# A change to a kernel

A Trainium2 kernel in raw Bass. Each change is traced through the code before it is run; then its result is given, and at the end why.

## The inputs

From the reference program:

~~~python
kernel_name = 'mk_adj_resnorm_d4_adj_r2_5aa681'
~~~

The reference program's inputs, by name, type and shape:

~~~text
x: float32 [16, 512, 128]
adj: float32 [16, 512, 512]
L0_gnn_weight: float32 [128, 128]
L0_gnn_bias: float32 [128]
L1_gnn_W1: float32 [5, 128, 256]
L1_gnn_b1: float32 [5, 256]
L1_gnn_W2: float32 [5, 256, 128]
L1_gnn_b2: float32 [5, 128]
L1_gnn_fusion_w: float32 [5]
L2_gnn_W_w: float32 [128, 128]
L2_gnn_W_b: float32 [128]
L2_gnn_a_w: float32 [256]
L2_gnn_a_b: float32 [1]
L3_gnn_w_se: float32 [3, 128]
L3_gnn_b_se: float32 [3]
L3_gnn_conv1_w: float32 [128, 128, 1]
L3_gnn_bn1_g: float32 [128]
L3_gnn_bn1_b: float32 [128]
L3_gnn_bn1_m: float32 [128]
L3_gnn_bn1_v: float32 [128]
L3_gnn_conv2_w: float32 [128, 128, 17]
L3_gnn_bn2_g: float32 [128]
L3_gnn_bn2_b: float32 [128]
L3_gnn_bn2_m: float32 [128]
L3_gnn_bn2_v: float32 [128]
L3_gnn_w_msg: float32 [128, 128]
L3_gnn_b_msg: float32 [128]
L3_gnn_w_ih: float32 [384, 256]
L3_gnn_b_ih: float32 [384]
L3_gnn_w_hh: float32 [384, 128]
L3_gnn_b_hh: float32 [384]
~~~

## The kernel

This version passes the check below. Parts that the changes do not touch are left out, as marked.

~~~python
import concourse.bass as bass
from concourse import mybir
from contextlib import ExitStack
B, N, D = 16, 512, 128
NC = N // 128
HID = 256
GROUPS = [[(0, 25)], [(0, 9)], [(0, 1), (9, 15)], [(6, 9), (12, 15)], [(3, 6), (9, 12)]]
NG = len(GROUPS)
NODES = 25
PT, PJ = 3, 5
NT = PT + 1
R = PJ * NODES
SUB = 15
NU = R + (NG - 1) * PJ * SUB
SPAN = [(g[0][0], g[-1][1]) for g in GROUPS]
TAPS = 17
PAD = TAPS // 2
EVEN, ODD = TAPS // 2 + 1, TAPS // 2
HALF = N // 2
# ... lines 20 to 25 left out
A1, A2, WB, G1, BB1, M1, V1, G2, BB2, M2, V2, BIH, BHH, HB = 0, 1, 2, 3, 4, 5, 6, 7, 8, 9, 10, 11, 14, 17
NROWS = HB + NG * HID // 128
# ... lines 28 to 31 left out
def network_kernel(nc, a, out):
# ... lines 33 to 36 left out
    X = mybir.AxisListType.X
    ctx = ExitStack()
    with ctx:
# ... lines 40 to 45 left out
        def f(ap):
            return ap.bitcast(f32)
# ... lines 48 to 50 left out
        bank = low + [pair[:, 0, :], pair[:, 1, :], ctx.enter_context(nc.psum_tensor("bank7", [128, 512], f32))]
# ... lines 52 to 55 left out
        AG_BANK = bank[5]
# ... lines 57 to 59 left out
        ident = sb("ident", [128, 128])
        ones = sb("ones", [128, 128])
# ... lines 62 to 71 left out
        msg_bias = sb("msg_bias", [64, NC, D], f32r)
        ones_r = sb("ones_r", [64, 128], f32r)
        cols = sb("cols", [128, NROWS])
        bn_scale = sb("bn_scale", [128, 2])
# ... lines 76 to 79 left out
        adj_nat = [sb(f"adj_nat{i}", [128, NC, N]) for i in range(2)]
        x_nat = [sb(f"x_nat{i}", [128, NC, D]) for i in range(2)]
# ... lines 82 to 86 left out
        x_hi = sb("x_hi", [128, NC, D], f32r)
        x_lo = sb("x_lo", [128, NC, D], f32r)
        x1 = sb("x1", [128, NC, D])
        x2 = sb("x2", [128, NC, D])
        y3 = sb("y3", [128, NC, D])
        agg_sb = sb("agg_sb", [128, N])
# ... lines 93 to 96 left out
        x3 = sb("x3", [128, NC, D])
        st = [sb(f"st{i}", [128, NC, 6]) for i in range(4)]
        mv = [sb(f"mv{i}", [128, NC, 2]) for i in range(4)]
        ve = [sb(f"ve{i}", [128, NC]) for i in range(4)]
        rs = [sb(f"rs{i}", [128, NC]) for i in range(4)]
        aT = [sb(f"aT{i}", [128, NC, N]) for i in range(2)]
        first = ExitStack()
# ... lines 104 to 112 stand in the diff
        nat_c2 = xt[0][:, :, :, :].rearrange("p j c d -> p (j c d)")[:, 0:D * TAPS].rearrange("p (i k) -> p i k", k=TAPS)
        nat_sum = xt[1][:, :, :, :].rearrange("p j c d -> p (j c d)")[:, 0:D * ODD].rearrange("p (i k) -> p i k", k=ODD)
        aPT = [early(f"aPT{i}", [128, NC, R]) for i in range(2)]
        TTs = early("TTs", [128, PT, R])
        xP = early("xP", [128, PT, D])
        x1P = early("x1P", [128, PT, D])
        A5 = early("A5", [128, NT, NG, R])
        U = A5[:, 0:PT].rearrange("p t g n -> p t (g n)")[:, :, 0:NU]
        nadjT = early("nadjT", [128, NT, NG, R])
        U0 = early("U0", [128, NG, NODES])
        hT0 = early("hT0", [128, 2 * NG, NODES])
        red0 = early("red0", [128, D])
        hw1 = early("hw1", [128, NG, HID])
        hw2 = early("hw2", [128, NG, 2, D])
# ... lines 127 to 134 left out
        nat_se = early("nat_se", [128, 128])
        nat_c1 = early("nat_c1", [128, 128])
        abc = early("abc", [128, 2, 128])
        msg_bias_f = early("msg_bias_f", [64, NC, D])
        vrows = early("vrows", [32, 128])
        fw = early("fw", [128, 4, NG])
# ... lines 141 to 143 left out
        deg = early("deg", [128, 4, NT * NG])
# ... lines 145 to 147 left out
        mvP = early("mvP", [128, PT, 2])
        veP = early("veP", [128, PT])
        rsP = early("rsP", [128, PT])
# ... lines 151 to 172 left out
        base = sb("base", [128, 2, HALF])
# ... lines 174 to 182 left out
        def hold(eng, s, count):
            if not (isinstance(count, int) and count <= 0):
                eng.wait_ge(s, count)
                eng.nop(nofuse=True)
        def over_graphs(eng, step):
            end = B - 3
            def fixed(b):
                step(lambda k: b + k, lambda k: 16 * ((b + k) // 2 + 1), b % 2, lambda k: b + k,
                     lambda k: 0 <= b + k < B, 16 * b)
            for b in range(0, 1):
                fixed(b)
            with eng.Fori(1, end, 2) as b:
                v = [eng.snap(b + k) for k in range(0, 5)]
                d = [eng.snap(b * 8 + k) for k in (8, 24, 40)]
                o = [eng.snap(b * 16 + k) for k in (0, 16)]
                for h in range(2):
                    step(lambda k, h=h: v[h + k], lambda k, h=h: d[(h + k + 1) // 2], (1 + h) % 2,
                         lambda k, h=h: b + (h + k), lambda k: True, o[h])
            for b in range(end, B + 1):
                fixed(b)
        def three(pe, o, lh, ll, rh, rl, start, stop):
            nc.tensor.matmul(o, lh, rh, start=start, stop=False)
            nc.tensor.matmul(o, lh, rl, start=False, stop=False)
            return nc.tensor.matmul(o, ll, rh, start=False, stop=stop)
        def ch(c):
            return slice(c * 128, (c + 1) * 128)
        def bc(ap, n):
            return ap.unsqueeze(1).to_broadcast([ap.shape[0], n, ap.shape[-1]])
        def spread(ap, n):
            return ap.unsqueeze(2).to_broadcast([ap.shape[0], ap.shape[-1], n])
# ... lines 213 to 216 left out
        x_in, adj_in, f_in = sems("x_in", 2), sems("adj_in", 2), sems("f_in", 2)
        fused_out = sem("fused_out")
        pe_aT, ac_aT, dv_aTlo = sems("pe_aT", NC), sems("ac_aT", NC), sems("dv_aTlo", NC)
        ac_xhi, dv_xlo, po_xb = sem("ac_xhi"), sem("dv_xlo"), sem("po_xb")
        pe_agg1, ac_agg1, pe_out0, dv_y1 = sem("pe_agg1"), sem("ac_agg1"), sem("pe_out0"), sem("dv_y1")
        dv_st, dv_mv, dv_ve, po_rs = sems("dv_st", 4), sems("dv_mv", 4), sems("dv_ve", 4), sems("po_rs", 4)
# ... lines 223 to 227 left out
        pe_out2, dv_q0, dv_q1, dv_dq, dv_y3, dv_x3 = [sem(n) for n in (
            "pe_out2", "dv_q0", "dv_q1", "dv_dq", "dv_y3", "dv_x3")]
        before = []
        def ready(names):
# ... lines 232 to 239 stand in the diff
        q_wps, q_whi, q_wlo = ready("q_wps q_whi q_wlo")
        q_fuse, q_fe, q_own, q_x1c, q_nP, q_aThi = ready("q_fuse q_fe q_own q_x1c q_nP q_aThi")
        q_aP, q_aPT, q_TT, q_TTs, q_o = ready("q_aP q_aPT q_TT q_TTs q_o")
        q_xPb, q_rsP = ready("q_xPb q_rsP")
        q_A1, q_A5, q_dg1, q_dg2, q_dgz, q_dgp, q_dgi, q_B, q_BT, q_nT = ready("q_A1 q_A5 q_dg1 q_dg2 q_dgz q_dgp q_dgi q_B q_BT q_nT")
        q_U0, q_U0s, q_hid0, q_S0, q_S0s, q_o0 = ready("q_U0 q_U0s q_hid0 q_S0 q_S0s q_o0")
        q_U, q_Us, q_hid, q_hT, q_S2, q_S2s, q_o2, q_ob, q_fu = ready("q_U q_Us q_hid q_hT q_S2 q_S2s q_o2 q_ob q_fu")
        blocks = ([nat_w1[:, :], nat_ww[:, 1, :], nat_se[:, :]], [nat_se[:, :], nat_c1[:, :]]
                  + [nat_ih[:, g, h, :] for g in range(3) for h in range(2)] + [nat_hh[:, g, :] for g in range(3)]
# ... lines 249 to 255 stand in the diff
            if i < TAPS:
                return TAP + 2 * (i - EVEN) + 1
            return TAP + TAPS - 1 if i == TAPS + EVEN - 1 else SUMTAP + i - TAPS
        with nc.Block() as block:
            @block.sync
# ... lines 261 to 272 stand in the diff
                    sp.dma_start(xt[t][:, :, :, :].rearrange("p j c d -> p j (c d)"),
# ... lines 274 to 285 stand in the diff
                x_tile(1)
                x_tile(2)
                for j in range(PJ):
# ... lines 289 to 299 left out
                for row in (0, 32):
                    for c in range(NC):
                        sp.dma_start(msg_bias_f[row:row + 1, c, :], a["L3_gnn_b_msg"].unsqueeze(0)).then_inc(q_mbf, 16)
            @block.gpsimd
# ... lines 304 to 314 stand in the diff
                g.memset(msg_bias_f[:, :, :], 0.0).then_inc(q_zero, 1)
                pool.wait_ge(q_ident, 1)
                pool.wait_ge(q_zero, 2)
# ... lines 318 to 340 left out
            def _(act):
# ... lines 342 to 351 left out
                def copy_rows(t):
                    act.wait_ge(q_aP, t + 1)
                    if t > 1:
                        act.wait_ge(q_TT, t - 1)
                    s.activation(aPT[t % 2][:, :, :], bank[4 if t == 0 else 7][:, 0:NC * R].rearrange(
# ... lines 357 to 363 stand in the diff
                def relu_hidden(gi):
                    for h in range(2):
# ... lines 366 to 368 left out
                        lo, hi = SPAN[gi]
# ... lines 370 to 378 left out
                def round_weights(k):
                    act.wait_ge(q_wps, k + 2)
                    w_bank = W_BANK[k + 1]
                    if k < 0:
                        s.activation(wseT[:, :], w_bank[:, 256:259], ACT.Identity)
                        s.activation(plainT[:, :, 0:D], w_bank[:, 0:256].rearrange("p (a b) -> p a b", a=2),
                                     ACT.Identity).then_inc(q_whi, 1)
                    else:
                        s.activation(w_hi[:, 4 * k:4 * k + 4, :], w_bank[:, :].rearrange("p (a b) -> p a b", a=4),
                                     ACT.Identity).then_inc(q_whi, 1)
                act.wait_ge(x_in[0], 16)
                s.activation(x_hi[:, :, :], x_nat[0][:, :, :], ACT.Identity).then_inc(ac_xhi, 1)
# ... lines 391 to 452 stand in the diff
            def _(dve):
# ... lines 454 to 457 left out
                def degrees(rows_, lo, hi, k):
                    d = deg[0:rows_, :, lo:hi]
                    dve.wait_ge(q_A5, k)
                    v.tensor_scalar(d[:, 1], d[:, 3], 0.0, None, ALU.is_equal).then_inc(q_dg1, 1)
                    dve.wait_ge(q_dg1, k)
                    v.tensor_tensor(d[:, 0], d[:, 3], d[:, 1], ALU.add).then_inc(q_dg2, 1)
                    v.tensor_scalar(d[:, 1], d[:, 1], -1.0, 1.0, ALU.mult, ALU.add).then_inc(q_dgz, 1)
                def inverse_degrees(rows_, lo, hi, k):
                    dve.wait_ge(q_dgz, k)
                    dve.wait_ge(q_dgp, k)
# ... lines 468 to 473 stand in the diff
                                    spread(deg[0:R, 3, NG * t:NG * t + 4], R), ALU.mult).then_inc(q_nT, 1)
                def rest_of_weights(k):
                    if k >= 0:
                        dve.wait_ge(q_whi, k + 2)
                        v.tensor_tensor(w_lo[:, 4 * k:4 * k + 4, :], W_BANK[k + 1][:, :].rearrange("p (a b) -> p a b", a=4),
                                        f(w_hi[:, 4 * k:4 * k + 4, :]), ALU.subtract).then_inc(q_wlo, 1)
# ... lines 480 to 506 left out
                v.memset(CM, 0.0).then_inc(q_mask, 1)
                dve.wait_ge(q_mask, 1)
                for gi, spans in enumerate(GROUPS):
# ... lines 510 to 546 stand in the diff
                                ALU.add).then_inc(dv_y1, 1)
                hold(dve, dv_y1, 1)
                first_statistics(0, lambda c: x1[:, c, :])
# ... lines 550 to 560 stand in the diff
                for c in range(1, NC):
# ... lines 562 to 577 stand in the diff
                dve.wait_ge(q_fe, 1)
                v.reduce_sum(fmx[:, 1:2], fw[:, 2, :], X).then_inc(q_fuse, 1)
                dve.wait_ge(q_fuse, 3)
# ... lines 581 to 584 left out
                v.scalar_tensor_tensor(hb2[0:R, :, :], hb2[0:R, :, :], -1.0, spread(wm[0:R, :], D), ALU.mult,
                                       ALU.mult).then_inc(q_fuse, 1)
                dve.wait_ge(q_fuse, 6)
                v.reduce_sum(hsum[0:R, :], hb2[0:R, :, :].rearrange("p g d -> p d g"), X).then_inc(q_fuse, 1)
# ... lines 589 to 594 stand in the diff
                v.tensor_tensor(c12[:, 0:1], c12[:, 0:1], ab_col[:, :], ALU.add)
# ... lines 596 to 599 left out
                dve.wait_ge(q_ww, 16 * 3)
# ... lines 601 to 609 stand in the diff
                for gi in range(NG):
                    o = bank[4][0:NODES, ch(gi)] if gi < 4 else bank[6][0:NODES, 0:D]
# ... lines 612 to 622 left out
                hold(dve, dv_st[1], 1)
# ... lines 624 to 631 stand in the diff
                hold(dve, dv_x2, 1)
# ... lines 633 to 637 left out
                for c in range(NC):
                    hold(dve, ac_xs[c], 1)
                    v.scalar_tensor_tensor(x_lo[:, c, 1:D], x2[:, c, 1:D], pef[:, 1, c:c + 1], f(x_hi[:, c, 1:D]),
                                           ALU.mult, ALU.subtract).then_inc(dv_xs[c], 1)
# ... lines 642 to 647 stand in the diff
                v.tensor_tensor(bn_bias[:, :], cols[:, M1:M2 + 1:M2 - M1], bn_scale[:, :], ALU.mult).then_inc(q_bns, 1)
                dve.wait_ge(q_bns, 2)
                v.tensor_tensor(bn_bias[:, :], cols[:, BB1:BB2 + 1:BB2 - BB1], bn_bias[:, :], ALU.subtract)
# ... lines 651 to 653 left out
                v.tensor_scalar(gate_bias[:, 2:3], cols[:, BHH + 2:BHH + 3], 0.5, None, ALU.mult).then_inc(q_gb, 1)
# ... lines 655 to 667 stand in the diff
                                ALU.add).then_inc(q_nP, 1)
                hold(dve, q_nP, 1)
                for t in range(PT):
# ... lines 671 to 673 left out
                for t in range(PT):
                    last = v.bn_aggr(mvP[0:R, t, :], stP[0:R, t, :])
# ... lines 676 to 681 stand in the diff
                                pef[:, 0, :].rearrange("p (b c) -> p b c", b=2), ALU.mult).then_inc(dv_q0, 1)
# ... lines 683 to 687 left out
                for c in range(NC):
# ... lines 689 to 725 stand in the diff
            @block.tensor
            def _(pe):
# ... lines 728 to 734 stand in the diff
                    last.then_inc(q_aP, 1)
                def block_rows(t):
                    pe.wait_ge(q_B, t + 1)
                    if t == 0:
                        for gi in range(NG):
                            last = t_.transpose(bank[6][0:NODES, NODES * gi:NODES * (gi + 1)],
                                                A5[0:NODES, 0, gi, 0:NODES], ident[0:NODES, 0:NODES])
                    else:
                        for mc in (t - 1, 3):
                            pe.wait_ge(ac_aT[mc], 1)
                        for gi in range(NG):
                            o = bank[t - 1][0:R, R * gi:R * (gi + 1)] if gi < 4 else bank[3][0:R, R * (t - 1):R * t]
                            last = t_.transpose(o, A5[0:R, t, gi, :], ident[0:R, 0:R])
                    last.then_inc(q_BT, 1)
                def own_sums(t, graphs):
                    pe.wait_ge(q_aPT, t + 1)
# ... lines 751 to 758 stand in the diff
                    pe.wait_ge(q_TTs, t + 1)
                    return t_.matmul(bank[7][0:R, ch(t)], TTs[:, t, :], w0[:, :], start=True, stop=True)
                def hidden(gi):
                    pe.wait_ge(q_Us, PT)
                    lo, hi = SPAN[gi]
# ... lines 764 to 789 left out
                def transpose_weights(k):
                    for i, w in enumerate(blocks[0] if k < 0 else blocks[1][4 * k:4 * k + 4]):
                        last = t_.transpose(W_BANK[k + 1][:, ch(i)], w, ident[:, :])
                    last.then_inc(q_wps, 1)
                def transpose_second(mc):
                    if mc > 1:
                        pe.wait_ge(dv_aTlo[mc - 2], 2)
                    for c in range(NC):
                        last = t_.transpose(AT_BANK[mc % 2][:, ch(c)], adj_nat[1][:, c, ch(mc)], ident[:, :])
                    last.then_inc(pe_aT[mc], 1)
# ... lines 800 to 804 left out
                pe.wait_ge(adj_in[0], 16)
                for mc in range(NC):
# ... lines 807 to 826 stand in the diff
                    last = t_.matmul(AG_BANK[:, ch(c)], agg_sb[:, ch(c)], w0[:, :], start=True, stop=True)
# ... lines 828 to 839 stand in the diff
                for j in range(2):
# ... lines 841 to 855 stand in the diff
                    o = bank[5][0:NODES, ch(gi)] if gi < 4 else bank[6][0:NODES, 0:D]
# ... lines 857 to 875 stand in the diff
                    pe.wait_ge(dv_xs[mc], 1)
# ... lines 877 to 907 stand in the diff
                for t in range(PT):
                    t_.matmul(bank[2 + t][:, 0:R], x1P[0:R, t, :], nadjT[0:R, t + 1, 0, :], start=True, stop=True)
# ... lines 910 to 926 stand in the diff
                pe.wait_ge(q_mb, 3)
                pe.wait_ge(q_wlo, NW // 4)
# ... lines 929 to 1468 left out
~~~

## The check

Each version is built for the chip and then run in the instruction-level simulator with its race detector on. The run must end, and the outputs must be finite and agree with the reference within bounds. A version can fail by a data race, a semaphore race, a deadlock, NaN or inf, wrong values, a read of memory that it has not written, or a refusal by the build. The simulator fills memory that was never written with NaN and refuses most reads of bytes that still belong to an earlier tile. The race detector takes semaphore waits and drains, with what follows from them, as order. Queue order serves between TensorE's matmuls and transposes, except in the row-tile case below; on another engine it does not order a compute instruction's write after an earlier compute instruction's read, whatever the distance. It also counts as data races, when nothing orders them, two engines on one PSUM bank and 32-partition quadrant, reads included; two matmuls from different row tiles of one tiling mode into one bank and quadrant; and two Pool instructions in which different Q7 cores both read or both write the same 16 partitions, the cores being counted from each operand's start partition. A wait on an engine's compute instruction covers its earlier compute instructions. Most reads of SBUF or PSUM bytes last written under another tensor's name are refused, padding included.

## Change 1, to the kernel above

~~~diff
--- before.py
+++ after.py
@@ -104,9 +104,11 @@
         def early(name, shape, dt=f32):
             return first.enter_context(nc.sbuf_tensor(name, shape, dt))
         flat1 = adj_nat[1][:, :, :].rearrange("p c m -> p (c m)")
-        A0 = flat1[:, 0:NT * R].rearrange("p (t n) -> p t n", t=NT)
-        CM = flat1[:, 512:512 + NG * R].rearrange("p (g n) -> p g n", g=NG)
-        GM = flat1[:, 1152:1152 + NG * R].rearrange("p (g n) -> p g n", g=NG)
+        CM = flat1[:, 0:NG * R].rearrange("p (g n) -> p g n", g=NG)
+        GM = flat1[:, 640:640 + NG * R].rearrange("p (g n) -> p g n", g=NG)
+        BD = flat1[:, 1280:1280 + R]
+        EY = flat1[:, 1408:1408 + NODES]
+        AB = flat1[:, 1440:1440 + NT * NODES].rearrange("p (t n) -> p t n", t=NT)
         adjP = aT[1][:, 0:PT, :]
         S0, tmp0 = prod[:, 0], prod[:, 1]
         xt = [early(f"xt{i}", [128, PJ, NC, D]) for i in range(PT)]
@@ -232,8 +234,8 @@
             made = [nc.alloc_semaphore(name=name) for name in names.split()]
             before.extend(made)
             return made
-        q_zero, q_ident, q_mask, q_mt, q_gm, q_unit = ready("q_zero q_ident q_mask q_mt q_gm q_unit")
-        q_cst, q_cst2, q_row, q_blk, q_adjP, q_xP, q_h, q_ww, q_wt, q_wc2, q_mbf = ready("q_cst q_cst2 q_row q_blk q_adjP q_xP q_h q_ww q_wt q_wc2 q_mbf")
+        q_zero, q_ident, q_bd, q_mask, q_mt, q_gm, q_unit = ready("q_zero q_ident q_bd q_mask q_mt q_gm q_unit")
+        q_cst, q_cst2, q_row, q_adjP, q_xP, q_h, q_ww, q_wt, q_wc2, q_mbf = ready("q_cst q_cst2 q_row q_adjP q_xP q_h q_ww q_wt q_wc2 q_mbf")
         q_xr = ready("q_xr0 q_xr1 q_xr2")
         q_cols, q_colsb, q_bnv, q_bnr, q_bns, q_sc1, q_sc2, q_sum = ready("q_cols q_colsb q_bnv q_bnr q_bns q_sc1 q_sc2 q_sum")
         q_abc, q_v, q_vsb, q_c12, q_gb, q_mb = ready("q_abc q_v q_vsb q_c12 q_gb q_mb")
@@ -249,7 +251,8 @@
                   + [nat_c2[:, :, k] for k in range(TAPS)] + [nat_sum[:, :, k] for k in range(ODD)])
         W_BANK = [bank[i] for i in (4, 1, 4, 6, 5, 0, 1, 6, 5, 0)]
         TT_BANK = [bank[4], bank[7], bank[0]]
-        LATE = [[4], [5], [6, 7], [8], []]
+        LATE = [[2], [3], [4, 5], [6, 7], [8]]
+        LATE_AT = [[2], [3], [], [], []]
         def tapblk(i):
             if i < EVEN:
                 return TAP + 2 * i
@@ -261,12 +264,7 @@
             def _(sp):
                 sp.dma_start(x_nat[0][:, :, :], x_v[0]).then_inc(x_in[0], 16)
                 sp.dma_start(adj_nat[0][:, :, :], adj_v[0]).then_inc(adj_in[0], 16)
-                sp.wait_ge(q_zero, 1)
                 rows = a["adj"][1:B].rearrange("(t j) n m -> j n t m", j=PJ)
-                sp.dma_start(A0[0:NODES, 0, 0:NODES], a["adj"][0, 0:NODES, 0:NODES]).then_inc(q_blk, 16)
-                for j in range(PJ):
-                    sp.dma_start(A0[NODES * j:NODES * (j + 1), 1:NT, NODES * j:NODES * (j + 1)],
-                                 rows[j, 0:NODES, :, 0:NODES]).then_inc(q_blk, 16)
                 for j in range(PJ):
                     sp.dma_start(adjP[NODES * j:NODES * (j + 1), :, :], rows[j, 0:NODES]).then_inc(q_adjP, 16)
                 def x_tile(t):
@@ -274,12 +272,13 @@
                                  a["x"][1 + PJ * t:1 + PJ * (t + 1)].rearrange("j (p c) d -> p j (c d)", p=128)).then_inc(q_xr[t], 16)
                 x_tile(0)
                 sp.dma_start(hw1[:, :, :], a["L1_gnn_W1"].rearrange("g i h -> i g h")).then_inc(q_h, 16)
-                sp.dma_start(hw2[:, :, :, :], a["L1_gnn_W2"].rearrange("g (h p) o -> p g h o", h=2)).then_inc(q_h, 16)
                 for dst, src in ((fw[:, 0, :], a["L1_gnn_fusion_w"].partition_broadcast(128)),
                                  (hb2[:, :, :], a["L1_gnn_b2"].partition_broadcast(128)),
                                  (ab_col[:, :], a["L2_gnn_a_b"].partition_broadcast(128)),
                                  (se_bias[:, :], a["L3_gnn_b_se"].partition_broadcast(128))):
                     sp.dma_start(dst, src).then_inc(q_cst2, 16)
+                sp.dma_start(hw2[:, :, :, :], a["L1_gnn_W2"].rearrange("g (h p) o -> p g h o", h=2)).then_inc(q_h, 16)
+                sp.wait_ge(q_zero, 1)
                 sp.dma_start(nat_ww[:, 0, :], a["L2_gnn_W_w"]).then_inc(q_ww, 16)
                 sp.dma_start(nat_ww[:, 1, :], a["L3_gnn_w_msg"]).then_inc(q_ww, 16)
                 sp.dma_start(nat_se[0:3, :], a["L3_gnn_w_se"]).then_inc(q_ww, 16)
@@ -304,11 +303,17 @@
             def _(pool):
                 g = nc.gpsimd
                 g.memset(ident[:, :], 0.0)
-                g.memset(nat_se[:, :], 0.0)
-                g.memset(A0, 0.0).then_inc(q_zero, 1)
+                g.memset(BD, 1.0)
+                g.memset(nat_se[:, :], 0.0).then_inc(q_zero, 1)
                 pool.wait_ge(q_zero, 1)
                 g.affine_select(out=ident[:, :], in_=ident[:, :], compare_op=ALU.not_equal, fill=1.0, base=0,
                                 pattern=[[-1, 128]], channel_multiplier=1).then_inc(q_ident, 1)
+                BD3 = BD[0:R].rearrange("p (j n) -> p j n", j=PJ)
+                g.affine_select(out=BD3, in_=BD3, compare_op=ALU.is_ge, fill=0.0, base=0,
+                                pattern=[[-NODES, PJ], [0, NODES]], channel_multiplier=1).then_inc(q_bd, 1)
+                pool.wait_ge(q_bd, 1)
+                g.affine_select(out=BD3, in_=BD3, compare_op=ALU.is_ge, fill=0.0, base=NODES - 1,
+                                pattern=[[NODES, PJ], [0, NODES]], channel_multiplier=-1).then_inc(q_bd, 1)
                 for tile_, value in ((neg_half[:, :], -0.5), (ones[:, :], 1.0), (f(ones_r[:, :]), 1.0), (c1[:, :, :], 0.0),
                                      (plainT[:, 0, D:DX], 0.0), (f(G[:, :, :, :]), 0.0)):
                     g.memset(tile_, value)
@@ -357,7 +362,10 @@
                         "p (c r) -> p c r", c=NC), ACT.Identity).then_inc(q_aPT, 1)
                 def copy_sums(t):
                     act.wait_ge(q_TT, t + 1)
-                    s.activation(TTs[:, t, :], TT_BANK[t][:, 0:R], ACT.Identity).then_inc(q_TTs, 1)
+                    s.activation(TTs[:, t, 0:R - NODES].rearrange("p (j n) -> p j n", n=NODES),
+                                 TT_BANK[t][:, 0:(PJ - 1) * R].rearrange("p (j n) -> p j n", n=R)[:, :, 0:NODES], ACT.Identity)
+                    s.activation(TTs[:, t, R - NODES:R], TT_BANK[t][:, (PJ - 1) * R - NODES:(PJ - 1) * R], ACT.Identity
+                                 ).then_inc(q_TTs, 1)
                 def copy_u(t):
                     act.wait_ge(q_U, t + 1)
                     s.activation(U[:, t, :], bank[2 + t][:, 0:NU], ACT.Identity).then_inc(q_Us, 1)
@@ -391,62 +399,60 @@
                 for mc in range(NC):
                     act.wait_ge(pe_aT[mc], 1)
                     s.activation(aT_hi[:, mc, :], bank[mc][:, :], ACT.Identity).then_inc(q_aThi, 1)
+                act.wait_ge(q_cols, 1)
+                s.activation(cols[:, :], bank[7][:, 0:NROWS], ACT.Identity).then_inc(q_colsb, 1)
+                act.wait_ge(pe_agg1, 1)
+                s.activation(agg_sb[:, :], AG_BANK[:, :], ACT.Identity).then_inc(ac_agg1, 1)
                 copy_rows(0)
                 copy_rows(1)
-                act.wait_ge(pe_agg1, 1)
-                s.activation(agg_sb[:, :], AG_BANK[:, :], ACT.Identity).then_inc(ac_agg1, 1)
-                act.wait_ge(q_cols, 1)
-                s.activation(cols[:, :], bank[7][:, 0:NROWS], ACT.Identity).then_inc(q_colsb, 1)
-                for mc in range(NC):
+                for mc in (2, 0, 1, 3):
                     act.wait_ge(dv_aTlo[mc], 1)
                     s.activation(aT[0][:, mc, :], bank[mc][:, :], ACT.Identity).then_inc(ac_aT[mc], 1)
-                copy_rows(2)
                 act.wait_ge(q_U0, 1)
                 s.activation(U0[:, :, :], bank[6][:, 0:R].rearrange("p (g n) -> p g n", g=NG), ACT.Identity).then_inc(q_U0s, 1)
                 copy_sums(0)
+                copy_rows(2)
+                act.wait_ge(q_fuse, 2)
+                s.activation(fw[:, 2, :], fw[:, 1, :], ACT.Exp).then_inc(q_fe, 1)
                 act.wait_ge(q_v, 1)
                 s.activation(v12[:, :, :], bank[7][:, 128:384].rearrange("p (a b) -> p a b", a=2),
                              ACT.Identity).then_inc(q_vsb, 1)
-                act.wait_ge(q_fuse, 2)
-                s.activation(fw[:, 2, :], fw[:, 1, :], ACT.Exp).then_inc(q_fe, 1)
                 act.wait_ge(q_S0, 1)
                 s.activation(S0[0:NODES, 0:4, :], bank[5][0:NODES, :].rearrange("p (g d) -> p g d", g=4), ACT.Identity)
                 s.activation(S0[0:NODES, 4, :], bank[6][0:NODES, 0:D], ACT.Identity).then_inc(q_S0s, 1)
+                copy_sums(1)
+                round_weights(-1)
                 act.wait_ge(dv_f, 1)
                 s.activation(pef[:, 1, :], ef[:, 1, :], ACT.Exp, bias=c12[:, 1:2]).then_inc(ac_pf, 1)
                 hold(act, ac_pf, 1)
                 for c in range(NC):
                     s.activation(x_hi[:, c, 1:D], x2[:, c, 1:D], ACT.Identity, scale=pef[:, 1, c:c + 1]).then_inc(ac_xs[c], 1)
-                copy_sums(1)
-                round_weights(-1)
+                copy_sums(2)
                 act.wait_ge(dv_e, 1)
                 s.activation(pef[:, 0, :], ef[:, 0, :], ACT.Exp, bias=c12[:, 0:1]).then_inc(ac_pe, 1)
                 act.wait_ge(pe_agg2, 1)
                 s.activation(agg_sb[:, :], AG_BANK[:, :], ACT.Identity).then_inc(ac_agg2, 1)
+                round_weights(0)
                 act.wait_ge(x_in[1], 16)
                 s.activation(x_hi[:, :, :], x_nat[1][:, :, :], ACT.Identity).then_inc(ac_xhi, 1)
-                copy_sums(2)
-                round_weights(0)
                 round_weights(1)
-                act.wait_ge(q_mbf, 16 * 2 * NC)
-                s.activation(msg_bias[:, :, :], msg_bias_f[:, :, :], ACT.Identity).then_inc(q_mb, 1)
                 def split_second(mc):
                     act.wait_ge(pe_aT[mc], 2)
                     s.activation(aT_hi[:, mc, :], AT_BANK[mc % 2][:, :], ACT.Identity)
                     s.activation(aT[1][:, mc, :], AT_BANK[mc % 2][:, :], ACT.Identity).then_inc(ac_aT[mc], 1)
                 split_second(0)
-                round_weights(2)
-                round_weights(3)
-                split_second(1)
                 for t in range(PT):
                     copy_u(t)
                 relu_hidden(0)
-                split_second(2)
-                split_second(3)
+                split_second(1)
+                act.wait_ge(q_mbf, 16 * 2 * NC)
+                s.activation(msg_bias[:, :, :], msg_bias_f[:, :, :], ACT.Identity).then_inc(q_mb, 1)
                 for gi in range(NG):
                     copy_s2(gi)
                     if gi + 1 < NG:
                         relu_hidden(gi + 1)
+                    for mc in LATE_AT[gi]:
+                        split_second(mc)
                     for k in LATE[gi]:
                         round_weights(k)
             @block.vector
@@ -468,6 +474,13 @@
                     v.tensor_tensor(deg[0:rows_, 3, lo:hi], deg[0:rows_, 2, lo:hi], deg[0:rows_, 1, lo:hi],
                                     ALU.mult).then_inc(q_dgi, 1)
                     dve.wait_ge(q_dgi, k)
+                def mask_blocks(t):
+                    for gi in range(NG):
+                        last = v.tensor_tensor_reduce(A5[0:R, t, gi, :].rearrange("p (j n) -> p j n", j=PJ),
+                                                      bc(AB[0:R, t, :], PJ),
+                                                      GM[0:R, gi, :].rearrange("p (j n) -> p j n", j=PJ), 1.0, 0.0,
+                                                      ALU.mult, ALU.add, deg[0:R, 3, NG * t + gi:NG * t + gi + 1])
+                    return last
                 def scale_columns(t):
                     dve.wait_ge(q_BT, t + 1)
                     v.tensor_tensor(nadjT[0:R, t, 0:4, :], bank[t - 1][0:R, 0:4 * R].rearrange("p (a b) -> p a b", a=4),
@@ -510,37 +523,40 @@
                     for lo, hi in spans:
                         last = v.memset(CM[:, gi, :].rearrange("p (j n) -> p j n", n=NODES)[:, :, lo:hi], 1.0)
                 last.then_inc(q_mask, 1)
+                dve.wait_ge(q_ident, 1)
+                v.reduce_sum(EY[0:R], ident[0:R, 0:R].rearrange("p (j n) -> p n j", n=NODES), X).then_inc(q_A1, 1)
                 dve.wait_ge(q_zero, 2)
                 v.memset(f(G[:, :, 0, 11:13]), 1.0)
                 v.memset(f(G[:, :, 1, 9:11]), 1.0)
                 dve.wait_ge(q_mt, 1)
                 v.tensor_tensor(GM[0:R, 0:4, :], bank[5][0:R, 0:4 * R].rearrange("p (a b) -> p a b", a=4), CM[0:R, 0:4, :], ALU.mult)
-                v.tensor_tensor(GM[0:R, 4, :], bank[6][0:R, 0:R], CM[0:R, 4, :], ALU.mult)
+                v.tensor_tensor(GM[0:R, 4, :], bank[6][0:R, 0:R], CM[0:R, 4, :], ALU.mult).then_inc(q_gm, 1)
                 v.tensor_copy(rm[0:R, 0:4], bank[5][0:R, 0:3 * R + 1:R])
                 v.tensor_copy(rm[0:R, 4:5], bank[6][0:R, 0:1]).then_inc(q_gm, 1)
+                dve.wait_ge(q_bd, 2)
+                dve.wait_ge(q_gm, 1)
+                v.tensor_tensor(GM[0:R, :, :], GM[0:R, :, :], bc(BD[0:R], NG), ALU.mult).then_inc(q_gm, 1)
                 dve.wait_ge(ac_xhi, 1)
                 v.tensor_tensor(x_lo[:, :, :], x_nat[0][:, :, :], f(x_hi[:, :, :]), ALU.subtract).then_inc(dv_xlo, 1)
                 for mc in range(NC):
                     rest_of_adjacency(mc)
-                dve.wait_ge(q_blk, 16 * (PJ + 1))
-                dve.wait_ge(q_gm, 1)
-                dve.wait_ge(q_ident, 1)
-                v.tensor_tensor(A0[0:R], A0[0:R], bc(ident[0:R, 0:R], NT), ALU.add).then_inc(q_A1, 1)
-                hold(dve, q_A1, 1)
+                dve.wait_ge(adj_in[0], 16)
+                dve.wait_ge(q_gm, 3)
+                v.tensor_tensor(AB[0:NODES, 0, :], adj_nat[0][0:NODES, 0, 0:NODES], ident[0:NODES, 0:NODES], ALU.add
+                                ).then_inc(q_A1, 1)
+                hold(dve, q_A1, 2)
                 for gi in range(NG):
-                    last = v.tensor_tensor_reduce(A5[0:NODES, 0, gi, 0:NODES], A0[0:NODES, 0, 0:NODES], GM[0:NODES, gi, 0:NODES],
+                    last = v.tensor_tensor_reduce(A5[0:NODES, 0, gi, 0:NODES], AB[0:NODES, 0, :], GM[0:NODES, gi, 0:NODES],
                                                   1.0, 0.0, ALU.mult, ALU.add, deg[0:NODES, 3, gi:gi + 1])
                 last.then_inc(q_A5, 1)
                 degrees(NODES, 0, NG, 1)
-                for t in range(1, NT):
-                    for gi in range(NG):
-                        last = v.tensor_tensor_reduce(A5[0:R, t, gi, :], A0[0:R, t, :], GM[0:R, gi, :], 1.0, 0.0,
-                                                      ALU.mult, ALU.add, deg[0:R, 3, NG * t + gi:NG * t + gi + 1])
-                last.then_inc(q_A5, 1)
+                dve.wait_ge(q_adjP, 16 * PJ)
+                v.tensor_tensor(AB[0:R, 1:NT, :], adjP[0:R, :, 0:NODES], bc(EY[0:R], PT), ALU.add).then_inc(q_A1, 1)
+                hold(dve, q_A1, 3)
+                mask_blocks(1)
                 inverse_degrees(NODES, 0, NG, 1)
                 v.tensor_tensor(A5[0:NODES, 0, :, 0:NODES], A5[0:NODES, 0, :, 0:NODES],
                                 spread(deg[0:NODES, 3, 0:NG], NODES), ALU.mult).then_inc(q_B, 1)
-                degrees(R, NG, NT * NG, 2)
                 dve.wait_ge(pe_out0, 1)
                 dve.wait_ge(po_xb, 1)
                 v.tensor_tensor(x1[:, :, :], AG_BANK[:, :].rearrange("p (c d) -> p c d", c=NC), x1[:, :, :],
@@ -550,11 +566,7 @@
                 dve.wait_ge(q_BT, 1)
                 v.tensor_tensor(nadjT[0:NODES, 0, :, 0:NODES], bank[6][0:NODES, 0:R].rearrange("p (g n) -> p g n", g=NG),
                                 spread(deg[0:NODES, 3, 0:NG], NODES), ALU.mult).then_inc(q_nT, 1)
-                dve.wait_ge(q_colsb, 1)
-                dve.nop(nofuse=True)
-                for j in range(2):
-                    last = v.tensor_scalar(abc[:, j, :], ones[:, :], cols[:, A1 + j:A1 + j + 1], None, ALU.mult)
-                last.then_inc(q_abc, 1)
+                mask_blocks(2)
                 hold(dve, po_rs[0], 1)
                 v.tensor_scalar(x1[:, 0, :], x1[:, 0, :], mv[0][:, 0, 0:1], rs[0][:, 0:1], ALU.subtract,
                                 ALU.mult).then_inc(dv_x1, 1)
@@ -562,16 +574,20 @@
                     last = v.tensor_scalar(x2[:, c, :], x1[:, c, :], mv[0][:, c, 0:1], rs[0][:, c:c + 1],
                                            ALU.subtract, ALU.mult)
                 last.then_inc(dv_x1r, 1)
+                mask_blocks(3).then_inc(q_A5, 1)
+                degrees(R, NG, NT * NG, 2)
+                dve.wait_ge(q_colsb, 1)
+                dve.nop(nofuse=True)
                 v.tensor_scalar(bn_bias[:, :], cols[:, V1:V2 + 1:V2 - V1], EPS, None, ALU.add).then_inc(q_bnv, 1)
-                inverse_degrees(R, NG, NT * NG, 2)
-                for t in range(1, NT):
-                    v.tensor_tensor(A5[0:R, t], A5[0:R, t], spread(deg[0:R, 3, NG * t:NG * (t + 1)], R), ALU.mult).then_inc(q_B, 1)
+                for j in range(2):
+                    last = v.tensor_scalar(abc[:, j, :], ones[:, :], cols[:, A1 + j:A1 + j + 1], None, ALU.mult)
+                last.then_inc(q_abc, 1)
                 dve.wait_ge(q_cst2, 16 * 4)
                 v.reduce_max(fmx[:, 0:1], fw[:, 0, :], X).then_inc(q_fuse, 1)
                 dve.wait_ge(q_fuse, 1)
                 v.tensor_scalar(fw[:, 1, :], fw[:, 0, :], fmx[:, 0:1], None, ALU.subtract).then_inc(q_fuse, 1)
                 dve.wait_ge(q_hid0, 1)
-                v.tensor_tensor(hT0[:, :, :], bank[4][:, 0:2 * NG * NODES].rearrange("p (g n) -> p g n", n=NODES),
+                v.tensor_tensor(hT0[:, :, :], bank[2][:, 0:2 * NG * NODES].rearrange("p (g n) -> p g n", n=NODES),
                                 spread(cols[:, HB:HB + 2 * NG], NODES), ALU.add).then_inc(q_own, 1)
                 dve.wait_ge(q_own, 1)
                 v.tensor_scalar(hT0[:, :, :], hT0[:, :, :], 0.0, None, ALU.max).then_inc(q_own, 2)
@@ -589,6 +605,9 @@
                 dve.wait_ge(q_fuse, 7)
                 dve.wait_ge(dv_x1, 1)
                 v.tensor_tensor(fused_in[0][:, :], x1[0:NODES, 0, :], hsum[0:NODES, :], ALU.subtract).then_inc(q_x1c, 1)
+                inverse_degrees(R, NG, NT * NG, 2)
+                for t in range(1, NT):
+                    v.tensor_tensor(A5[0:R, t], A5[0:R, t], spread(deg[0:R, 3, NG * t:NG * (t + 1)], R), ALU.mult).then_inc(q_B, 1)
                 dve.wait_ge(q_vsb, 1)
                 v.tensor_copy(c12[:, :], bank[7][:, 384:386]).then_inc(q_c12, 1)
                 dve.wait_ge(q_c12, 1)
@@ -601,9 +620,6 @@
                 dve.nop(nofuse=True)
                 v.tensor_scalar(nat_w1[:, 1:D], nat_ww[:, 0, 1:D], nat_ww[:, 0, 0:1], None, ALU.subtract)
                 v.tensor_copy(nat_w1[:, 0:1], cols[:, WB:WB + 1]).then_inc(q_sc1, 1)
-                scale_columns(1)
-                scale_columns(2)
-                scale_columns(3)
                 dve.wait_ge(q_own, 4)
                 dve.wait_ge(q_o0, 1)
                 dve.nop(nofuse=True)
@@ -624,8 +640,7 @@
                 v.bn_aggr(mv[1][:, 0, :], st[1][:, 0, :]).then_inc(dv_mv[1], 1)
                 hold(dve, dv_mv[1], 1)
                 v.tensor_scalar(ve[1][:, 0:1], mv[1][:, 0, 1:2], EPS, None, ALU.add).then_inc(dv_ve[1], 1)
-                v.tensor_tensor(nadjT[0:R, 1:NT, 4, :], bank[3][0:R, 0:PT * R].rearrange("p (a b) -> p a b", a=PT),
-                                spread(deg[0:R, 3, NG + 4:NT * NG:NG], R), ALU.mult).then_inc(q_nT, 1)
+                scale_columns(1)
                 hold(dve, po_rs[1], 1)
                 v.tensor_scalar(x2[:, 0, :], x1[:, 0, :], mv[1][:, 0, 0:1], rs[1][:, 0:1], ALU.subtract,
                                 ALU.mult).then_inc(dv_x2, 1)
@@ -642,6 +657,10 @@
                 for c in range(NC):
                     last = dot(0, c)
                 last.then_inc(dv_e, 1)
+                scale_columns(2)
+                scale_columns(3)
+                v.tensor_tensor(nadjT[0:R, 1:NT, 4, :], bank[3][0:R, 0:PT * R].rearrange("p (a b) -> p a b", a=PT),
+                                spread(deg[0:R, 3, NG + 4:NT * NG:NG], R), ALU.mult).then_inc(q_nT, 1)
                 dve.wait_ge(q_bnr, 1)
                 v.tensor_tensor(bn_scale[:, :], bn_scale[:, :], cols[:, G1:G2 + 1:G2 - G1], ALU.mult).then_inc(q_bns, 1)
                 dve.wait_ge(q_bns, 1)
@@ -655,13 +674,6 @@
                 dve.wait_ge(q_wt, 16 * 3)
                 dve.nop(nofuse=True)
                 v.tensor_scalar(nat_c1[:, :], nat_c1[:, :], bn_scale[:, 0:1], None, ALU.mult).then_inc(q_sc1, 1)
-                dve.wait_ge(q_bns, 2)
-                dve.wait_ge(q_wc2, 16)
-                dve.nop(nofuse=True)
-                v.tensor_scalar(nat_c2, nat_c2, bn_scale[:, 1:2], None, ALU.mult).then_inc(q_sc2, 1)
-                dve.wait_ge(q_sc2, 1)
-                dve.wait_ge(q_TT, 2)
-                v.tensor_tensor(nat_sum, nat_c2[:, :, 0:TAPS - 1:2], nat_c2[:, :, 1:TAPS:2], ALU.add).then_inc(q_sum, 1)
                 dve.wait_ge(q_o, 1)
                 dve.wait_ge(q_xPb, 1)
                 v.tensor_tensor(x1P[0:R, :, :], bank[7][0:R, 0:PT * D].rearrange("p (t d) -> p t d", t=PT), xP[0:R, :, :],
@@ -676,6 +688,13 @@
                 last.then_inc(q_nP, 1)
                 hold(dve, q_nP, 3)
                 v.tensor_scalar(veP[0:R, :], mvP[0:R, :, 1], EPS, None, ALU.add).then_inc(q_nP, 1)
+                rest_of_weights(0)
+                rest_of_weights(1)
+                hold(dve, q_rsP, 1)
+                for t in range(PT):
+                    last = v.tensor_scalar(x1P[0:R, t, :], x1P[0:R, t, :], mvP[0:R, t, 0:1], rsP[0:R, t:t + 1], ALU.subtract,
+                                           ALU.mult)
+                last.then_inc(q_nP, 1)
                 hold(dve, pe_out2, 1)
                 hold(dve, ac_pe, 1)
                 v.tensor_tensor(dq[:, 0, :].rearrange("p (b c) -> p b c", b=2), OUT2[:, :, :, D],
@@ -689,37 +708,35 @@
                     last = v.scalar_tensor_tensor(y3[:, c, :], OUT2[:, c // 2, c % 2, 0:D], dq[:, 2, c:c + 1],
                                                   x2[:, c, :], ALU.mult, ALU.add)
                 last.then_inc(dv_y3, 1)
+                dve.wait_ge(q_bns, 2)
+                dve.wait_ge(q_wc2, 16)
+                dve.nop(nofuse=True)
+                v.tensor_scalar(nat_c2, nat_c2, bn_scale[:, 1:2], None, ALU.mult).then_inc(q_sc2, 1)
+                dve.wait_ge(q_sc2, 1)
+                dve.wait_ge(q_TT, 2)
+                v.tensor_tensor(nat_sum, nat_c2[:, :, 0:TAPS - 1:2], nat_c2[:, :, 1:TAPS:2], ALU.add).then_inc(q_sum, 1)
                 hold(dve, dv_y3, 1)
                 first_statistics(2, lambda c: y3[:, c, :])
-                rest_of_weights(0)
-                rest_of_weights(1)
-                hold(dve, q_rsP, 1)
-                for t in range(PT):
-                    last = v.tensor_scalar(x1P[0:R, t, :], x1P[0:R, t, :], mvP[0:R, t, 0:1], rsP[0:R, t:t + 1], ALU.subtract,
-                                           ALU.mult)
-                last.then_inc(q_nP, 1)
-                hold(dve, po_rs[2], 1)
-                for c in range(NC):
-                    last = v.tensor_scalar(x3[:, c, :], y3[:, c, :], mv[2][:, c, 0:1], rs[2][:, c:c + 1], ALU.subtract, ALU.mult)
-                last.then_inc(dv_x3, 1)
-                rest_of_weights(2)
-                rest_of_weights(3)
-                dve.wait_ge(ac_xhi, 2)
-                v.tensor_tensor(x_lo[:, :, :], x_nat[1][:, :, :], f(x_hi[:, :, :]), ALU.subtract).then_inc(dv_xlo, 1)
                 def rest_of_second(mc):
                     dve.wait_ge(ac_aT[mc], 2)
                     v.tensor_tensor(aT_lo[:, mc, :], AT_BANK[mc % 2][:, :], f(aT_hi[:, mc, :]), ALU.subtract
                                     ).then_inc(dv_aTlo[mc], 1)
                 rest_of_second(0)
                 rest_of_second(1)
-                rest_of_second(2)
-                rest_of_second(3)
+                hold(dve, po_rs[2], 1)
+                for c in range(NC):
+                    last = v.tensor_scalar(x3[:, c, :], y3[:, c, :], mv[2][:, c, 0:1], rs[2][:, c:c + 1], ALU.subtract, ALU.mult)
+                last.then_inc(dv_x3, 1)
+                dve.wait_ge(ac_xhi, 2)
+                v.tensor_tensor(x_lo[:, :, :], x_nat[1][:, :, :], f(x_hi[:, :, :]), ALU.subtract).then_inc(dv_xlo, 1)
                 dve.wait_ge(q_mb, 1)
                 v.tensor_tensor(msg_bias_f[32:64, :, :], msg_bias_f[32:64, :, :], f(msg_bias[32:64, :, :]), ALU.subtract
                                 ).then_inc(q_mb, 1)
                 dve.wait_ge(q_mb, 2)
                 v.tensor_copy(msg_bias[32:64, :, :], msg_bias_f[32:64, :, :]).then_inc(q_mb, 1)
                 for gi in range(NG):
+                    for mc in LATE_AT[gi]:
+                        rest_of_second(mc)
                     for k in LATE[gi]:
                         rest_of_weights(k)
                     add_group(gi)
@@ -728,7 +745,7 @@
                 t_ = nc.tensor
                 def transpose_rows(t):
                     if t > 1:
-                        pe.wait_ge(q_colsb, 1)
+                        pe.wait_ge(q_aPT, t)
                     o = bank[4 if t == 0 else 7]
                     for mc in range(NC):
                         last = t_.transpose(o[:, R * mc:R * (mc + 1)], adjP[0:R, t, mc:N:NC], ident[0:R, 0:R])
@@ -751,8 +768,9 @@
                     pe.wait_ge(q_xr[t], 16)
                     for j in graphs:
                         for mc in range(NC):
-                            last = t_.matmul(TT_BANK[t][:, NODES * j:NODES * (j + 1)], xt[t][:, j, mc, :],
-                                             aPT[t % 2][:, mc, NODES * j:NODES * (j + 1)], start=(mc == 0), stop=(mc == NC - 1))
+                            lo = 0 if j < PJ - 1 else NODES
+                            last = t_.matmul(TT_BANK[t][:, 100 * j:100 * (j + 1)], xt[t][:, j, mc, :],
+                                             aPT[t % 2][:, mc, lo:lo + 100], start=(mc == 0), stop=(mc == NC - 1))
                     if PJ - 1 in graphs:
                         last.then_inc(q_TT, 1)
                 def own_outputs(t):
@@ -807,20 +825,20 @@
                     for c in range(NC):
                         last = t_.transpose(bank[mc][:, ch(c)], adj_nat[0][:, c, ch(mc)], ident[:, :])
                     last.then_inc(pe_aT[mc], 1)
-                pe.wait_ge(q_adjP, 16 * PJ)
-                transpose_rows(0)
-                transpose_rows(1)
+                pe.wait_ge(q_row, 16 * 13)
+                pe.wait_ge(q_gm, 2)
+                t_.transpose(bank[7][:, 0:NROWS], vrows[0:NROWS, :], ident[0:NROWS, 0:NROWS]).then_inc(q_cols, 1)
                 pe.wait_ge(ac_xhi, 1)
                 pe.wait_ge(dv_xlo, 1)
-                pe.wait_ge(q_gm, 1)
                 for mc in range(NC):
                     pe.wait_ge(dv_aTlo[mc], 1)
                     last = three(pe, AG_BANK[:, :], x_hi[:, mc, :], x_lo[:, mc, :], aT_hi[:, mc, :], aT_lo[:, mc, :],
                                  mc == 0, mc == NC - 1)
                 last.then_inc(pe_agg1, 1)
-                pe.wait_ge(q_row, 16 * 13)
-                pe.wait_ge(q_aPT, 2)
-                t_.transpose(bank[7][:, 0:NROWS], vrows[0:NROWS, :], ident[0:NROWS, 0:NROWS]).then_inc(q_cols, 1)
+                pe.wait_ge(q_adjP, 16 * PJ)
+                pe.wait_ge(q_colsb, 1)
+                transpose_rows(0)
+                transpose_rows(1)
                 pe.wait_ge(ac_agg1, 1)
                 pe.wait_ge(q_cst, 16 * 2)
                 for c in range(NC):
@@ -828,12 +846,19 @@
                 last.then_inc(pe_out0, 1)
                 block_rows(0)
                 transpose_rows(2)
-                own_sums(0, (0, 1, 2))
+                own_sums(0, (0, 1, 2, 3))
                 pe.wait_ge(dv_x1, 1)
                 pe.wait_ge(q_nT, 1)
                 t_.matmul(bank[6][:, 0:R].rearrange("p (g n) -> p g n", g=NG), x1[0:NODES, 0, :], nadjT[0:NODES, 0, :, 0:NODES],
                           start=True, stop=True).then_inc(q_U0, 1)
-                own_sums(0, (3, 4))
+                own_sums(0, (4,))
+                pe.wait_ge(q_U0s, 1)
+                pe.wait_ge(q_h, 16 * 2)
+                pe.wait_ge(ac_aT[2], 1)
+                for i in range(2 * NG):
+                    last = t_.matmul(bank[2][:, NODES * i:NODES * (i + 1)], hw1[:, i // 2, ch(i % 2)], U0[:, i // 2, :],
+                                     start=True, stop=True)
+                last.then_inc(q_hid0, 1)
                 pe.wait_ge(q_abc, 1)
                 pe.wait_ge(q_aPT, 3)
                 pe.wait_ge(q_ww, 16 * 3)
@@ -841,15 +866,6 @@
                     t_.matmul(bank[7][:, ch(1 + j)], abc[:, j, :], nat_ww[:, 0, :], start=True, stop=True)
                     last = t_.matmul(bank[7][:, 384 + j:385 + j], abc[:, j, :], cols[:, WB:WB + 1], start=True, stop=True)
                 last.then_inc(q_v, 1)
-                pe.wait_ge(q_U0s, 1)
-                pe.wait_ge(q_h, 16 * 2)
-                pe.wait_ge(q_TTs, 1)
-                for i in range(2 * NG):
-                    last = t_.matmul(bank[4][:, NODES * i:NODES * (i + 1)], hw1[:, i // 2, ch(i % 2)], U0[:, i // 2, :],
-                                     start=True, stop=True)
-                last.then_inc(q_hid0, 1)
-                block_rows(1)
-                block_rows(2)
                 pe.wait_ge(q_own, 3)
                 pe.wait_ge(dv_y1, 1)
                 for gi in range(NG):
@@ -857,19 +873,26 @@
                     for h in range(2):
                         last = t_.matmul(o, hT0[:, 2 * gi + h, :], hw2[:, gi, h, :], start=(h == 0), stop=(h == 1))
                 last.then_inc(q_S0, 1)
-                block_rows(3)
+                block_rows(1)
                 pe.wait_ge(q_S0s, 1)
+                pe.wait_ge(q_TTs, 1)
                 for gi in range(NG):
                     o = bank[4][0:NODES, ch(gi)] if gi < 4 else bank[6][0:NODES, 0:D]
                     last = t_.matmul(o, nadjT[0:NODES, 0, gi, 0:NODES], S0[0:NODES, gi, :], start=True, stop=True)
                 last.then_inc(q_o0, 1)
+                block_rows(2)
+                block_rows(3)
                 pe.wait_ge(q_c12, 1)
                 own_sums(1, range(PJ))
+                pe.wait_ge(q_nT, 2)
+                own_sums(2, range(PJ))
                 pe.wait_ge(q_own, 5)
                 pe.wait_ge(q_sc1, 1)
                 transpose_weights(-1)
-                pe.wait_ge(q_nT, 2)
-                own_sums(2, (0, 1, 2))
+                pe.wait_ge(q_TTs, 2)
+                for t in range(PT):
+                    last = own_outputs(t)
+                last.then_inc(q_o, 1)
                 pe.wait_ge(dv_pf, 1)
                 for mc in range(NC):
                     pe.wait_ge(ac_xs[mc], 1)
@@ -877,31 +900,20 @@
                     last = three(pe, AG_BANK[:, :], x_hi[:, mc, :], x_lo[:, mc, :], aT_hi[:, mc, :], aT_lo[:, mc, :],
                                  mc == 0, mc == NC - 1)
                 last.then_inc(pe_agg2, 1)
-                own_sums(2, (3,))
+                pe.wait_ge(q_wt, 16 * 3)
+                pe.wait_ge(q_sc1, 2)
+                pe.wait_ge(q_nT, 3)
+                transpose_weights(0)
                 pe.wait_ge(ac_agg2, 1)
                 pe.wait_ge(q_whi, 1)
                 pe.wait_ge(q_unit, 1)
                 for c in range(NC):
                     last = t_.matmul(OUT2[:, c // 2, c % 2, :], agg_sb[:, ch(c)], wwT, start=True, stop=True)
                 last.then_inc(pe_out2, 1)
-                own_sums(2, (4,))
-                for t in range(PT):
-                    last = own_outputs(t)
-                last.then_inc(q_o, 1)
-                pe.wait_ge(q_wt, 16 * 3)
-                pe.wait_ge(q_sc1, 2)
-                pe.wait_ge(q_nT, 3)
-                transpose_weights(0)
                 transpose_weights(1)
                 pe.wait_ge(adj_in[1], 16)
                 pe.wait_ge(q_TTs, PT)
                 transpose_second(0)
-                pe.wait_ge(q_sum, 1)
-                pe.wait_ge(dv_y3, 1)
-                transpose_weights(2)
-                transpose_weights(3)
-                pe.wait_ge(q_wlo, 1)
-                transpose_second(1)
                 pe.wait_ge(q_wlo, 2)
                 pe.wait_ge(q_nP, 5)
                 pe.wait_ge(q_nT, NT + 1)
@@ -910,17 +922,20 @@
                     t_.matmul(bank[2 + t][:, R:NU].rearrange("p (g j n) -> p g j n", g=NG - 1, j=PJ), x1P[0:R, t, :],
                               nadjT[0:R, t + 1, 1:NG, :].rearrange("p g (j n) -> p g j n", j=PJ)[:, :, :, 0:SUB],
                               start=True, stop=True).then_inc(q_U, 1)
-                transpose_second(2)
-                transpose_second(3)
                 hidden(0)
+                transpose_second(1)
+                pe.wait_ge(q_sum, 1)
+                pe.wait_ge(dv_y3, 1)
                 for gi in range(NG):
                     second_layer(gi)
                     if gi + 1 < NG:
                         hidden(gi + 1)
+                    for mc in LATE_AT[gi]:
+                        transpose_second(mc)
                     for k in LATE[gi]:
                         if k in (4, 5):
                             pe.wait_ge(dv_aTlo[k - 2], 2)
-                        else:
+                        elif k > 5:
                             pe.wait_ge(q_wlo, {6: 3, 7: 4, 8: 5}[k])
                         transpose_weights(k)
                     mix_nodes(gi)
~~~

### Trace

1. Hunks in order.
- flat1 views: A0 goes. CM, GM, BD, EY and AB are re-laid in adj_nat[1].
- q_blk is replaced by q_bd; LATE changes and LATE_AT is new.
- SP: the A0 loads go, and the q_zero wait moves ahead of the nat_ww loads.
- Pool: BD is built.
- ACT: copy_sums is strided; the copies, rounds and splits are reordered.
- DVE: mask_blocks is added; degrees, abc, scale_columns, nat_c2, rest_of_weights and rest_of_second move.
- PE: the cols transpose comes first, own sums are 100 columns wide, hid0 moves to bank 2, and the weight and second-graph transposes move.

2. Layout. PJ=5, so R=125 and NG*R=625. CM is 0..625, GM 640..1265, BD 1280..1405, EY 1408..1433, AB 1440..1540, inside 2048 floats. The regions are disjoint and belong to one tensor.

3. BD. `g.memset(BD, 1.0)` precedes the nat_se memset that raises q_zero to 1, and Pool waits for it. The first select keeps p-25j>=0. After `pool.wait_ge(q_bd, 1)` the second keeps 24-p+25j>=0. The result is the block diagonal. All operands start at partition 0, so each Q7 core keeps to its own 16 partitions. DVE reads BD after q_bd 2.

4. Are the values the same without the zeroed A0? EY sums ident over j, so EY[p,n] is 1 where p mod 25 is n. It waits for q_ident. AB[0:125,1:4] is adjP columns 0:25 plus EY, after `q_adjP, 16 * PJ`. mask_blocks broadcasts AB over five blocks and multiplies by GM, which was already multiplied by BD. Off-block elements are therefore written as zero. For graph 0, `adj_nat[0][0:NODES, 0, 0:NODES]` needs row n on partition n. The transposes into `bank[mc][:, ch(c)]`, contracted with x_hi[:, mc], imply row c*128+p, so chunk 0 is right. `hold(dve, q_A1, 2)` and `hold(dve, q_A1, 3)` order the reads.

5. q_gm counts 1 (GM group 4), 2 (rm), 3 (BD product), all on DVE. PE needs banks 5 and 6 free and waits for 2; graph 0's masking waits for 3. Every increment is from one in-order engine, so no count is ambiguous.

6. Wide sums. Block j lies at 100j. For j<4 it uses aPT columns 0:100, so graph j's part starts at 100j+25j=125j: 0, 125, 250, 375. The strided copy reads exactly those. For j=4 the columns are 25:125, so the part is 400+75=475..500, which the second copy reads. The total of 500 floats fits one 2 KiB bank. Each group closes before the next `start`, and as the Trainium skill states for PSUM, first_mm clears bits and not data, so finished blocks survive.

7. The wide banks now cover neighbours' columns.
- Bank 7: v12 and c12 occupy 128:386. `pe.wait_ge(q_c12, 1)` precedes own_sums(1), and c12 itself follows q_vsb. own_outputs follows q_TTs 2.
- Bank 4: `pe.wait_ge(q_TTs, 1)` now stands before the q_o0 matmuls.
- Bank 0: own_sums(2) follows q_nT 2, scale_columns(1)'s read; transpose_second(0) follows q_TTs 3.

8. hid0 in bank 2 waits for `ac_aT[2]`, whose ACT copy itself follows dv_aTlo[2]. block_rows(3) rewrites bank 2 only after q_own 3, which covers DVE's hT0 read. hw1 and hw2 are covered by q_h 32.

9. The cols transpose uses bank 7 first; transpose_rows(1) follows q_colsb and transpose_rows(2) follows q_aPT 2. copy_rows(2) waits for q_TT 1 before reusing aPT[0]. On ACT, copy_sums(0) and copy_rows(2) need U0, own_sums(0) and transpose_rows(2), which PE issues before waiting for q_aPT 3. No cycle there.

10. Middle section. q_nT runs 1, then scale_columns 2, 3, 4, then bank 3's read 5. PE waits for 2 for bank 0, 3 for bank 1, and 5 before U in banks 2 to 4. DVE reaches scale_columns(1) after q_o0, which PE raises before waiting for it. own_outputs(2) needs q_TTs 3; ACT reaches copy_sums(2) after dv_f and the ac_xs scalings, none of which need q_o.

11. Does `rest_of_weights(1)` ahead of `hold(dve, pe_out2, 1)` cycle? It needs q_whi 3, so transpose_weights(1), issued after the out2 matmuls. Those need ac_agg2, q_whi 1 and q_unit; transpose_weights(0) before them needs q_sc1 2 and q_nT 3, both raised earlier on DVE. No cycle.

12. Second graph and LATE. transpose_second(1) follows q_wlo 2, which frees bank 1. PE waits for q_sum and dv_y3 before weights 2 and 3; DVE raises both before rest_of_second(0). Group 0: PE does transpose_second(2) and weights 2, ACT does split 2 and round 2, DVE does rest 2 and rest_of_weights(2), in matching order. Weights 4 and 5 wait for dv_aTlo[2] and [3]; 6, 7 and 8 wait for q_wlo 3, 4 and 5, raised in groups 0, 1 and 2 while PE is in 3, 3 and 4. The final wait for 9 is met by group 4.

13. Does hidden(0), now ahead of the dv_y3 wait, touch the banks that DVE still reads through OUT2? Its output lines are left out. It waits for q_Us PT, so U's banks are free.

14. SP's removed q_zero wait protected A0, and nat_se's DMA still follows it. nat_c2 keeps q_wc2, q_bns 2 and q_TT 2.

15. Pool's order is left out. DVE now waits for po_rs[0] before `degrees(R, NG, NT * NG, 2)`, where degrees came first. If Pool waits for the second degree step before serving po_rs[0], DVE and Pool block each other; if it serves po_rs[0] first, all is well. q_rsP now precedes dv_ve[2], which suits a Pool that follows the former DVE order. The printed lines do not settle the first point, and the reload of adj_nat[1] is unseen too; q_A5 2 still follows every GM and AB read.

16. The printed lines show each widened or moved bank guarded and the values preserved. The riskiest new access is own_sums(1) over all of bank 7, closed by `pe.wait_ge(q_c12, 1)`. The remaining risk is a deadlock through Pool's unseen order. The forecast is a pass.

Verdict before the run: it passes the check (chance of passing: 64 in 100).

### Result

The version passed the check.

## Why change 1 passed

A near version failed with a data race:

~~~text
PsumBankConflict: PSUM bank conflict (core 0): PE WRITE(bank7) and the earlier Activation READ(bank7) both use PSUM bank 7, partitions 0-31, and nothing orders them: the earlier instruction is Activation instruction #38 and engine PE is only synchronized with Activation instructions through #36.
Prior Instruction I-195 : ACT Activation out=[dt.float32@TTs_set+225:[[375, 128], [1, 25]]] in=[dt.float32@bank7_set+475:[[512, 128], [1, 25]], 0, 1, 0] func=ActivationFunctionType.Identity  update:S[q_TTs]++1
[cut]
~~~

From that version to this one:

~~~diff
--- before.py
+++ after.py
@@ -194,6 +194,11 @@
             for b in range(0, 1):
                 fixed(b)
-            for b in range(1, end):
-                fixed(b)
+            with eng.Fori(1, end, 2) as b:
+                v = [eng.snap(b + k) for k in range(0, 5)]
+                d = [eng.snap(b * 8 + k) for k in (8, 24, 40)]
+                o = [eng.snap(b * 16 + k) for k in (0, 16)]
+                for h in range(2):
+                    step(lambda k, h=h: v[h + k], lambda k, h=h: d[(h + k + 1) // 2], (1 + h) % 2,
+                         lambda k, h=h: b + (h + k), lambda k: True, o[h])
             for b in range(end, B + 1):
                 fixed(b)
@@ -885,4 +890,5 @@
                 pe.wait_ge(q_sc1, 1)
                 transpose_weights(-1)
+                pe.wait_ge(q_TTs, 2)
                 for t in range(PT):
                     last = own_outputs(t)
~~~

The change widens `own_sums` to 100 columns per graph, so `copy_sums(1)` now reads bank 7 up to column 500. It also moves `own_outputs` ahead of PE's waits for `ac_agg2` and `q_whi`. The weak place is the first `own_outputs`: for t=0 its own wait is `pe.wait_ge(q_TTs, t + 1)`, a count of 1, which covers only the copy out of bank 4. It then writes `bank[7][0:R, ch(0)]`. The line that orders it is `pe.wait_ge(q_TTs, 2)`.

The near version lacks that line. Its message names ACT reading bank 7 from column 475 into TTs offset 225 = 125 + 100, the second copy of `copy_sums(1)`. PE was ordered only through Activation #36, likely the `q_S0s` copy, two instructions earlier.

In the kernel before the change, `pe.wait_ge(q_whi, 1)` stood before `own_outputs`; ACT raises it in `round_weights(-1)`, after `copy_sums(1)`. The rule is the check's, and the Trainium skill's for PSUM: two engines on one bank and quadrant need order even at disjoint columns.

On a chip. No chip run of this version is shown, and a pass in the simulator leaves that open.

The trace in hindsight. The forecast was right. Step 7 decided it: "own_outputs follows q_TTs 2" is the line that the near version lacks. Step 16 named `pe.wait_ge(q_c12, 1)` for the riskiest access; that guard is needed, but the run shows the neighbouring one on the same bank failing when absent.

The recounts hold: parts at 0, 125, 250, 375 and 475; q_nT up to 5; q_wlo 3, 4 and 5 raised in groups 0, 1 and 2.

Steps 7 and 12 place the second graph's transposes in banks 0 and 1, though AT_BANK is left out. Steps 13 and 15 rest on unseen lines: `hidden`'s output bank, Pool's order and the reload of adj_nat[1]. The pass settles these doubts for the simulator: no deadlock and no race there.

To carry over. When matmuls are moved earlier past other waits, recheck that the remaining wait covers the last read of the same PSUM bank by another engine, since a per-iteration count such as `t + 1` may cover a different bank's copy.
